# A change to a kernel

A Trainium2 kernel in raw Bass. Each change is traced through the code before it is run; then its result is given, and at the end why.

## The inputs

From the reference program:

~~~python
kernel_name = 'mk_macaron_d1_jaxref_r8_ea3fe9'
_drawn_inputs = setup_inputs
def setup_inputs(seed: int=0):
    np.random.seed(seed)
    _w = jnp.asarray
    def _L0_attn_setup():
        import jax, jax.numpy as jnp
        import numpy as np
        import math
        WINDOW = 64
        N_HEAD = 16
        key = jax.random.key(seed)
        ks = jax.random.split(key, 5)
        B, L, D = (2, 512, 128)
        s = 0.02
        return {'x': jax.random.normal(ks[0], (B, L, D), dtype=jnp.float32), 'Wq': jax.random.normal(ks[1], (D, D), dtype=jnp.float32) * s, 'bq': jnp.zeros((D,), jnp.float32), 'Wk': jax.random.normal(ks[2], (D, D), dtype=jnp.float32) * s, 'bk': jnp.zeros((D,), jnp.float32), 'Wv': jax.random.normal(ks[3], (D, D), dtype=jnp.float32) * s, 'bv': jnp.zeros((D,), jnp.float32), 'Wo': jax.random.normal(ks[4], (D, D), dtype=jnp.float32) * s, 'bo': jnp.zeros((D,), jnp.float32)}
    _L0_attn_in = _L0_attn_setup()
    def _L0_ffn_setup():
        import jax, jax.numpy as jnp
        import numpy as np
        B, L, D = (2, 128, 128)
        HID, E, K = (256, 8, 2)
        key = jax.random.key(seed)
        ks = jax.random.split(key, 4)
        std = 0.02
        return {'x': jax.random.normal(ks[0], (B, L, D), dtype=jnp.float32), 'router_scale': jnp.ones((D,), dtype=jnp.float32), 'router_w': jax.random.normal(ks[1], (D, E), dtype=jnp.float32) * std, 'gating_w': jax.random.normal(ks[2], (E, 2, HID, D), dtype=jnp.float32) * std, 'linear_w': jax.random.normal(ks[3], (E, HID, D), dtype=jnp.float32) * std, 'per_expert_scale': jnp.ones((E,), dtype=jnp.float32)}
    _L0_ffn_in = _L0_ffn_setup()
    _d = {'L0_attn_x': _L0_attn_in['x'], 'L0_attn_Wq': _L0_attn_in['Wq'], 'L0_attn_bq': _L0_attn_in['bq'], 'L0_attn_Wk': _L0_attn_in['Wk'], 'L0_attn_bk': _L0_attn_in['bk'], 'L0_attn_Wv': _L0_attn_in['Wv'], 'L0_attn_bv': _L0_attn_in['bv'], 'L0_attn_Wo': _L0_attn_in['Wo'], 'L0_attn_bo': _L0_attn_in['bo'], 'L0_ffn_router_scale': _L0_ffn_in['router_scale'], 'L0_ffn_router_w': _L0_ffn_in['router_w'], 'L0_ffn_gating_w': _L0_ffn_in['gating_w'], 'L0_ffn_linear_w': _L0_ffn_in['linear_w'], 'L0_ffn_per_expert_scale': _L0_ffn_in['per_expert_scale']}
    _x0 = _d['L0_attn_x']
    _d['L0_attn_x'] = jax.random.normal(jax.random.fold_in(jax.random.key(seed), 1), (16, 256, 128), dtype=_x0.dtype)
    del _x0
    return _d
def setup_inputs(seed=0):
    import zlib
    import numpy as np
    out = dict(_drawn_inputs(seed))
    spreads = {'L0_attn_bq': (0.0, 0.8),
     'L0_attn_bk': (0.0, 0.8),
     'L0_attn_bv': (0.0, 0.381),
     'L0_attn_bo': (0.0, 0.1),
     'L0_ffn_router_scale': (1.0, 0.6),
     'L0_ffn_per_expert_scale': (1.0, 0.6)}
    factors = {'L0_attn_Wq': 8.0,
     'L0_attn_Wk': 8.0,
     'L0_attn_Wv': 8.0,
     'L0_ffn_router_w': 8.0,
     'L0_ffn_gating_w': 8.0,
     'L0_ffn_linear_w': 8.0}
    for name, (base, spread) in spreads.items():
        noise = np.random.default_rng([zlib.crc32(name.encode()), seed]).standard_normal(out[name].shape)
        drawn = base * np.exp(spread * noise) if base else spread * noise
        out[name] = jnp.asarray(drawn.astype(out[name].dtype))
    for name, factor in factors.items():
        out[name] = (out[name] * factor).astype(out[name].dtype)
    return out
~~~

## The kernel

This version passes the check below. Parts that the changes do not touch are left out, as marked.

~~~python
from contextlib import ExitStack
import concourse.bass as bass
from concourse import mybir
F32 = mybir.dt.float32
I32 = mybir.dt.int32
U32 = mybir.dt.uint32
ALU = mybir.AluOpType
ACT = mybir.ActivationFunctionType
AX_X = mybir.AxisListType.X
P = 128
NSEQ, L, D = 16, 256, 128
T = NSEQ * L // P
TG = 4
GROUPS = T // TG
H, DH, W = 16, 8, 64
C = L // W
TS = L // P
ROWS32 = 32
HG = P // ROWS32
HQ = H // HG
# ... lines 21 to 27 stand in the diff
EW = GW + 2 * D
REGION = NSEQ * L + P
RING = 4
XRING = 2 * RING
SLOTS = -(-((NSEQ * L * TOPK + E * (P - 1)) // P) // XRING) * XRING
SPARE = SLOTS - NSEQ * L * TOPK // P + 1
DENSE = 0
ORDER = (1, 0, 2, 3, 4, 5, 6, 7)
SENT = tuple(g for g in ORDER if g != DENSE)
PHASE_SLOTS = (-(-((len(SENT) * TG * P * TOPK + E * (P - 1)) // P) // XRING) * XRING, SLOTS)
FIRST = (0, PHASE_SLOTS[0])
SENDS = (16 * TG * TOPK * len(SENT), 16 * TG * TOPK * (len(SENT) + GROUPS))
# ... lines 40 to 43 left out
BOUNDED = "computed on chip from counts that add up to the tokens"
# ... lines 45 to 49 left out
class Steps:
    def __init__(self, eng, sem):
        self.eng, self.sem, self.base, self.n = eng, sem, 0, 0
    def __call__(self, ins):
        self.n += 1
        ins.then_inc(self.sem, 1)
        self.eng.wait_ge(self.sem, self.base + self.n)
    def later(self, ins):
        self.n += 1
        ins.then_inc(self.sem, 1)
    def wait(self):
        self.eng.wait_ge(self.sem, self.base + self.n)
# ... lines 62 to 67 left out
def macaron(nc, x, wq, bq, wk, bk, wv, bv, wo, bo, rscale, rw, experts, pes, consts, picks, out):
# ... lines 69 to 73 left out
    with ExitStack() as ctx:
        def sb(name, shape, dt=F32):
            return ctx.enter_context(nc.sbuf_tensor(name, shape, dt))
        def sem(name):
            return ctx.enter_context(nc.semaphore(name))
        X = sb("X", [P, T, D])
        EXP = sb("EXP", [P, E * EW])
        WQ, WK, WV, WO = [sb(name, [P, D]) for name in ("WQ", "WK", "WV", "WO")]
# ... lines 82 to 84 left out
        RS, RW, RWS = sb("RS", [P, 1]), sb("RW", [P, E]), sb("RWS", [P, E])
# ... lines 86 to 89 left out
        for n in (P, P, P, HQ, E, E, E * (TG * GROUPS + 1), SLOTS * E, E * E, SLOTS, T, FILLERS):
            parts.append(CN[:, o:o + n])
            o += n
        IDN, BEFORE, ONES, HMASK, IOTA, REG0, KTH, SIOTA, TRI, SROW, TOKEN, FROW = parts
# ... lines 94 to 96 left out
        QM = sb("QM", [P, QRING, 2, HQ, W])
        K = sb("K", [P, KRING, L])
        VM = sb("VM", [P, KRING, 3, H * ROWS32])
        MB = [sb(f"MB{i}", [P, P]) for i in range(2)]
        PT = [sb(f"PT{i}", [P, HG, KINDS * P]) for i in range(2)]
        MOP = [sb(f"MOP{i}", [P, 3, P]) for i in range(2)]
        PVS, RD, OS = sb("PVS", [P, HG, P]), sb("RD", [P, H]), sb("OS", [P, H, DH])
        CW = sb("CW", [P, T, TOPK])
        NHALF, REPS, EULER = sb("NHALF", [P, T]), sb("REPS", [P, T]), sb("EULER", [P, T])
        FILL = sb("FILL", [P, FILLERS, D + 1])
        ALL, LN, RT = [{m: sb(f"{m}_{which}", [P, n]) for m in ("mean", "var", "vareps", "rstd", "msq", "stok", "shift")}
                       for which, n in (("all", T), ("ln", TG), ("rt", TG))]
        BST, BSTR = sb("BST", [P, T // PARTS, 6]), sb("BSTR", [P, TG, 6])
        MSUM, MDIF, M2S = [sb(name, [P, T // PARTS]) for name in ("MSUM", "MDIF", "M2S")]
# ... lines 111 to 126 stand in the diff
        CMP = sb("CMP", [P, E * (TG * GROUPS + 1)])
        SLT = sb("SLT", [P, SLOTS * E])
        EID, ST0 = sb("EID", [P, SLOTS]), sb("ST0", [P, SLOTS])
        ROWI, WOFI, TAILI = sb("ROWI", [P, SLOTS], I32), sb("WOFI", [P, SLOTS], I32), sb("TAILI", [P, E], I32)
# ... lines 131 to 133 left out
        AV = [sb(f"AV{i}", [P, HID]) for i in range(2)]
        WG = [sb(f"WG{i}", [P, GW]) for i in range(2)]
        YO = sb("YO", [P, XRING, D])
        DW, DA = sb("DW", [P, TG, E]), sb("DA", [P, TG, E])
        XA = sb("XA", [P, TG, D])
        XAT = sb("XAT", [P, L])
        PS = ctx.enter_context(nc.psum_tensor("PS", [P, 8, 512], F32))
        HPS = [PS[:, i, :] for i in range(2)]
        XTP = [PS[:, 2 + i, 0:P] for i in range(2)]
        YPS = [PS[:, 6 + i, 0:D] for i in range(2)]
        ABANK = [PS[:, i, :] for i in range(2)]
        BBANK = [PS[:, 2 + i, :] for i in range(HG)]
        M0, M1 = PS[:, 6, :], PS[:, 7, :]
# ... lines 147 to 153 stand in the diff
        consts_set = sem("consts_set")
        pool_consts = sem("pool_consts")
        dve_step, act_step, pool_step = sem("dve_step"), sem("act_step"), sem("pool_step")
        var_ready, rstd_ready, stok_ready = sem("var_ready"), sem("rstd_ready"), sem("stok_ready")
        diff_ready, exp_ready = sem("diff_ready"), sem("exp_ready")
        xn_ready, rt_done, xnt_ready = sem("xn_ready"), sem("rt_done"), sem("xnt_ready")
        lg_done, ind_ready, px_done = sem("lg_done"), sem("ind_ready"), sem("px_done")
        lg_used, px_used = sem("lg_used"), sem("px_used")
        idx_ready = sem("idx_ready")
        scattered = sem("scattered")
        tails_ready = sem("tails_ready")
# ... lines 165 to 170 left out
        yg_in, yg_used = [[sem(f"{name}{c}") for c in range(TOPK)] for name in ("yg_in", "yg_used")]
        results_in, combined = [sem(f"results_in{g}") for g in range(GROUPS)], sem("combined")
# ... lines 173 to 178 left out
        xa_ready, vx_done, xat_ready, v_ready = sem("xa_ready"), sem("vx_done"), sem("xat_ready"), sem("v_ready")
        vm_ready, vm_zeroed = [sem(f"vm_ready{i}") for i in range(KRING)], sem("vm_zeroed")
        qk_done, q_ready, k_ready, qm_ready = sem("qk_done"), sem("q_ready"), sem("k_ready"), sem("qm_ready")
        s23_done, r2_done, r3_done = sem("s23_done"), sem("r2_done"), sem("r3_done")
        m23_ready, m01_ready, mt_done, mt_ready = sem("m23_ready"), sem("m01_ready"), sem("mt_done"), sem("mt_ready")
# ... lines 184 to 189 stand in the diff
        stored, groups_sent, tiles_sent = sem("stored"), sem("groups_sent"), sem("tiles_sent")
        WEIGHT_LOADS = 12
        def tiles(g, n=TG):
            return bass.ds(g * TG, n)
        def group(i, ahead):
            g, r = divmod(i + ahead, TG)
            return g if r == 0 and 0 <= g < GROUPS else None
# ... lines 197 to 202 left out
        def two_halves(bank, v):
            return bank[:, v * P:(v + 1) * P].rearrange("p (a q) -> p a q", q=W)
# ... lines 205 to 208 left out
        def _(sp):
# ... lines 210 to 216 left out
            sp.dma_start(EXP[:, :], experts).then_inc(e_loaded, 16)
# ... lines 218 to 223 left out
            def ffn(ph):
                sp.wait_ge(tails_ready, ph + 1)
# ... lines 226 to 228 left out
                sp.wait_ge(table_ready, ph + 1)
                sp.wait_ge(tails_zeroed, 16 * E * (ph + 1))
                sp.wait_ge(xs_zeroed, 16)
                sp.wait_ge(scattered, SENDS[ph])
# ... lines 233 to 241 left out
                for r in range(XRING):
                    sp.wait_ge(ys_out[r], 16 * ((FIRST[ph] + PHASE_SLOTS[ph]) // XRING))
            def load_results(g, c):
                need(sp, yg_used[c], g - 1)
                sp.dma_start(YG[:, c, :, :], ys_tiles[:, c, tiles(g), :]).then_inc(yg_in[c], 16)
# ... lines 247 to 262 left out
            for g in range(GROUPS):
                for c in range(TOPK):
                    sp.dma_start(XN[:, c, g, :, 0:D], ys_tiles[:, c, tiles(g), :]).then_inc(results_in[g], 16)
            with sp.Fori(0, GROUPS - 1) as g:
                sp.wait_ge(combined, (g + 1) * TG)
                sp.dma_start(out_tiles[:, tiles(g), :], X[:, tiles(g), :]).then_inc(stored, 16)
# ... lines 269 to 272 left out
            sp.wait_ge(stored, 16 * (GROUPS + 1))
        @block.gpsimd
        def _(pool):
# ... lines 276 to 292 left out
            def exponentials(ph):
                pool.wait_ge(diff_ready, GROUPS * (ph + 1))
                some = slice(0 if ph else TG, T)
                pool.tensor_tensor(EX[:, some], EULER[:, some], DL[:, some], ALU.pow).then_inc(exp_ready, 1)
            def dense_exponentials():
                pool.wait_ge(diff_ready, ORDER.index(DENSE) + 1)
                pool.tensor_tensor(EX[:, tiles(DENSE)], EULER[:, 0:TG], DL[:, tiles(DENSE)], ALU.pow).then_inc(dense_exp, 1)
            def start_route(k):
                pool.wait_ge(idx_ready, k + 1)
                pool.wait_ge(xn2_ready, k + 1)
                pool.sem_inc(groups_sent, 1)
            def send_tile(place, i):
                for c in range(TOPK):
                    pool.indirect_dma_start(xs, bass.IndirectOffsetOnAxis(ap=IDX[:, place, c, i:i + 1], axis=0),
                                            XN[:, c, place, i, :], None).then_inc(scattered, 16)
            def route(k, place):
                start_route(k)
                for i in range(TG):
                    send_tile(place, i)
            def results(ph):
                with pool.Fori(0, PHASE_SLOTS[ph] // XRING) as i:
                    for r in range(XRING):
                        pool.wait_ge(yo_ready, FIRST[ph] + i * XRING + r + 1)
# ... lines 316 to 323 left out
            def mask_queries(s):
                pool.wait_ge(q_ready, s + 1)
                for a in range(TS):
                    t = s * TS + a
                    need(pool, r2_done, t - QRING + 1)
                    for h in range(2):
                        q = QS[:, s % 2, a * P + h * W:a * P + (h + 1) * W]
                        ins = pool.tensor_tensor(QM[:, t % QRING, h, :, :], q.unsqueeze(1).broadcast_to([P, HQ, W]),
                                                 HMASK.unsqueeze(2).broadcast_to([P, HQ, W]), ALU.mult)
                    ins.then_inc(qm_ready, 1)
            def attention_scales(g):
                pool.wait_ge(lnvar_ready, g + 1)
                need(pool, xa_ready, g)
                step(pool.tensor_tensor(LN["rstd"][:, :], LN["vareps"][:, :], NHALF[:, 0:TG], ALU.pow))
                pool.tensor_tensor(LN["shift"][:, :], LN["mean"][:, :], LN["rstd"][:, :], ALU.mult)\
                    .then_inc(lnshift_ready, 1)
            def output_bias(g):
                pool.wait_ge(xa_ready, g + 1)
                pool.wait_ge(bo_ready, 1)
                pool.tensor_tensor(X[:, tiles(g), :], X[:, tiles(g), :],
                                   BO[:, :].unsqueeze(1).broadcast_to([P, TG, D]), ALU.add).then_inc(bo_added, 1)
            def scales_of(g):
                pool.wait_ge(var_ready, PARTS + g + 1)
                router_scales(RT, slice(0, TG), PARTS + g)
                pool.tensor_tensor(RT["shift"][:, :], RT["mean"][:, :], RT["rstd"][:, :], ALU.mult)\
                    .then_inc(shift_ready, 1)
            def attend(i):
                if i % TS == 0 and seq(i // TS + 1):
                    mask_queries(i // TS + 1)
                if i == 0:
                    attention_scales(1)
                    output_bias(0)
                if (g := group(i, 7)) is not None:
                    attention_scales(g)
                if (g := group(i, 3)) is not None:
                    output_bias(g)
                if (g := group(i, -7)) is not None:
                    scales_of(g)
                g, part = divmod(i - 11, TG)
                if 0 <= g < GROUPS - 1:
# ... lines 364 to 379 stand in the diff
            for i in range(T + TAIL):
                attend(i)
            exponentials(1)
            results(1)
        @block.tensor
        def _(pe):
            offsets = [pe.alloc_register(f"weight_offset{r}") for r in range(RING)]
            def transposes_of_router(k, place, bank):
                pe.wait_ge(xn_ready, TG * (k + 1))
                need(pe, xnt_ready, k)
                for i in range(TG):
                    ins = pe.transpose(bank[:, i * P:(i + 1) * P], XN[:, 0, place, i, 0:D], IDN)
                ins.then_inc(rt_done, 1)
            def logits(k, bank, rows=XNT):
                need(pe, lg_used, k)
                pe.wait_ge(xnt_ready, k + 1)
                for i in range(TG):
                    ins = pe.matmul(bank[:, i * E:(i + 1) * E], rows[:, i * P:(i + 1) * P], RWS[:, :],
                                    start=True, stop=True)
                ins.then_inc(lg_done, 1)
# ... lines 400 to 408 stand in the diff
                def transpose_in(s, r, rounds):
                    pe.wait_ge(xs_in[r], 16 * (rounds + 1 + b // XRING))
                    pe.transpose(XTP[r % 2], XS[:, r, 0:D], IDN).then_inc(xt_done, 1)
                def load_offset(s, r):
                    pe.load(offsets[r % RING], WOFI[0:1, bass.ds(s, 1)])
                def gates(s, r):
                    pe.wait_ge(xst_ready, b + s + 1)
                    pe.wait_ge(wg_ready, b + s + 1)
                    for c in range(GW // P):
                        ins = pe.matmul(HPS[r % 2][:, c * P:(c + 1) * P], WG[r % 2][:, c * P:(c + 1) * P],
                                        XST[r % 2][:, :], start=True, stop=True)
                    ins.then_inc(h_done, 1)
                def down(s, r):
# ... lines 422 to 426 left out
                    for c in range(2):
                        ins = pe.matmul(YPS[r % 2], AV[r % 2][:, c * P:(c + 1) * P],
                                        EXP[:, bass.ds(o + (GW + c * D), D)], start=(c == 0), stop=(c == 1))
                    ins.then_inc(y_done, 1)
                def step(i, r):
                    s = i * XRING + r
                    last = isinstance(s, int) and s == n - 1
                    if not last:
                        transpose_in(s + 1, (r + 1) % XRING, i + (r + 1) // XRING)
                    gates(s, r)
                    if not (isinstance(s, int) and s == 0):
                        down(s - 1, (r - 1) % XRING)
                    load_offset(s, r)
                    if last:
                        down(s, r)
# ... lines 442 to 469 left out
            def round_one(i):
# ... lines 471 to 477 left out
                for v in range(KINDS):
# ... lines 479 to 481 left out
                    if blk(i + 1):
                        score(i + 1, 2, v)
                        ins = score(i + 1, 3, v)
                if blk(i + 1):
                    ins.then_inc(s23_done, 1)
            def round_two(i):
# ... lines 488 to 492 left out
                for v in range(KINDS):
# ... lines 494 to 496 left out
                    ins = score_t(j, 3, v)
                ins.then_inc(r2_done, 1)
            def round_three(i):
# ... lines 500 to 504 left out
                for v in range(KINDS):
                    if blk(j):
                        less_max(j, 2, v)
                        ins = less_max(j, 3, v)
                    if blk(i + 1):
                        score(i + 1, 0, v)
                        ins = score(i + 1, 1, v)
                ins.then_inc(r3_done, 1)
# ... lines 513 to 521 left out
            def stage(i):
                s, odd = (i + 1) // TS + 1, (i + 1) % TS
                if odd:
                    if seq(s):
                        for a in range(TS):
                            ins = pe.matmul(M0[:, a * P:(a + 1) * P], XAT[:, a * P:(a + 1) * P], WV[:, :],
                                            start=True, stop=True)
                    if seq(s + 1):
                        if (s + 1) * TS % TG == 0:
                            pe.wait_ge(xa_ready, (s + 1) * TS // TG + 1)
                        for a in range(TS):
                            ins = pe.transpose(M0[:, L + a * P:L + (a + 1) * P], XA[:, (s + 1) * TS % TG + a, :], IDN)
                    if seq(s) or seq(s + 1):
                        ins.then_inc(vx_done, 1)
# ... lines 536 to 539 left out
            def small_moves(i):
                for n in moved(i):
                    if n == 0:
                        ins = pe.transpose(M0[:, 0:P], MB[i % 2][:, :], IDN)
                    if n == 1:
                        pe.wait_ge(os_ready, i - 2)
                        ins = pe.transpose(M0[:, P:2 * P], OS[:, :, :].rearrange("p h v -> p (h v)"), IDN)
                    if n == 2:
                        pe.wait_ge(mt_ready, i)
                        ins = pe.matmul(M0[:, 2 * P:3 * P], MOP[(i - 1) % 2][:, 1, :], WO[:, :], start=True, stop=True)
                ins.then_inc(mt_done, 1)
            def to_tokens(t):
                pe.wait_ge(pvs_ready, t + 1)
                for b in range(HG):
                    ins = pe.transpose(M1[:, b * P:(b + 1) * P], PVS[:, b, :], IDN)
                ins.then_inc(to_done, 1)
            def router_part(i):
                if any(group(i, -lag) is not None for lag in (8, 9, 10)):
                    pe.wait_ge(*((pvs_ready, i - 1) if blk(i - 2) else (os_ready, T)))
                if (g := group(i, -8)) is not None:
                    pe.wait_ge(px_used, len(SENT) + g)
# ... lines 561 to 565 left out
            def router_part_used(i):
                if (g := group(i, -8)) is not None:
                    pe.wait_ge(xnt_ready, GROUPS + g + 1)
                if (g := group(i, -9)) is not None:
                    pe.wait_ge(lg_used, GROUPS + g + 1)
                if (g := group(i, -10)) is not None:
                    pe.wait_ge(px_used, len(SENT) + g + 1)
            def values(t):
# ... lines 574 to 580 left out
                for b in range(HG):
                    p = PT[t % 2][:, b, :].rearrange("p (r h q) -> p r h q", r=2, q=W)
                    out = two_halves(M1, b)
                    for r in (None,) if a == 0 else (0, 1):
                        w = 0 if a == 0 else 2 if r == 0 else 1
                        for h in range(HQ):
                            o = (b * HQ + h) * ROWS32
                            v = VM[:, s % KRING, w, o:o + ROWS32]
                            if r is None:
                                ins = pe.matmul(out[strip(h), :, :], v, p[:, :, h, :], start=True, stop=True)
                            else:
                                ins = pe.matmul(out[strip(h), r, :], v, p[:, r, h, :], start=True, stop=True)
                ins.then_inc(pv_done, 1)
# ... lines 594 to 614 left out
            pe.matmul(M1[:, 0:D], BVB[:, :], WO[:, :], start=True, stop=True).then_inc(bvo_done, 1)
            rows_bank, logits_bank, prefixes_bank = ROUTER
            def dense_gates(e, second):
                if second:
                    need(pe, dense_gated, e)
                else:
                    need(pe, dense_gelu, e)
                for c in (2, 3) if second else (0, 1):
                    ins = pe.matmul(PS[:, c, :], EXP[:, e * EW + c * P:e * EW + (c + 1) * P], XD, start=True, stop=True)
                ins.then_inc(dense_second if second else dense_first, 1)
            def dense_products(e):
                pe.wait_ge(dense_gated, e + 1)
                need(pe, dense_added, TG * e)
# ... lines 628 to 656 stand in the diff
            pe.wait_ge(dense_added, TG * E)
            pe.wait_ge(v_ready, 1)
            pe.wait_ge(xat_ready, 2)
            ffn(0)
            pe.wait_ge(yo_ready, PHASE_SLOTS[0])
            pe.wait_ge(picks_loaded, 16)
# ... lines 663 to 668 stand in the diff
            def router_rows(k, bank, rows):
                act.wait_ge(rt_done, k + 1)
                need(act, lg_done, k)
                act.copy(rows, bank).then_inc(xnt_ready, 1)
            def second_rows(place):
                act.copy(XN[:, 1, place, :, 0:D], XN[:, 0, place, :, 0:D]).then_inc(xn2_ready, 1)
            def ffn(ph):
                b, n = FIRST[ph], PHASE_SLOTS[ph]
# ... lines 677 to 684 left out
                def step(s, r):
                    if not (isinstance(s, int) and s == n - 1):
                        rows(s + 1, r + 1)
                    gelu(s, r)
# ... lines 689 to 719 left out
            def attention_rows(g):
                act.wait_ge(lnshift_ready, g + 1)
                for a in range(TG):
                    ins = normalised(XA[:, a, :], g * TG + a, LN, a)
                ins.then_inc(xa_ready, 1)
# ... lines 725 to 729 left out
            def attend(i):
# ... lines 731 to 743 left out
                if blk(i - 2):
                    act.wait_ge(pv_done, i - 1)
                    act.copy(PVS[:, :, :].rearrange("p b q -> p (b q)"), M1).then_inc(pvs_ready, 1)
# ... lines 747 to 758 left out
            def first_rows(k):
                g = ORDER[k]
                act.wait_ge(shifts_ready, g * PARTS // GROUPS + 1)
                for a in range(TG):
                    normalised(XN[:, 0, g, a, 0:D], g * TG + a, ALL, g * TG + a).then_inc(xn_ready, 1)
            def dense_gate(e):
                act.wait_ge(dense_first, e + 1)
                need(act, dense_gated, e - 1)
                act.activation(DG[e % 2], PS[:, 0:2, :], ACT.Gelu_apprx_tanh).then_inc(dense_gelu, 1)
# ... lines 768 to 792 left out
            for g in range(DIRECT, GROUPS):
                act.wait_ge(results_in[g], 16 * TOPK)
# ... lines 795 to 797 left out
        def _(dve):
# ... lines 799 to 803 left out
            def moments(st, at, sign=1.0, bst=BST):
                n = at.stop - at.start
                m0, q0, m1, q1 = (bst[:, 0:n, i] for i in (1, 2, 4, 5))
                step.wait()
# ... lines 808 to 810 left out
                step.later(dve.tensor_scalar(st["mean"][:, at], MSUM[:, 0:n], 0.5 * sign, None, ALU.mult))
                step(dve.scalar_tensor_tensor(out=MDIF[:, 0:n], in0=MDIF[:, 0:n], scalar=0.25, in1=MDIF[:, 0:n],
                                              op0=ALU.mult, op1=ALU.mult))
                step(dve.scalar_tensor_tensor(out=st["var"][:, at], in0=M2S[:, 0:n], scalar=1.0 / D, in1=MDIF[:, 0:n],
                                              op0=ALU.mult, op1=ALU.add))
                return dve.tensor_scalar(st["vareps"][:, at], st["var"][:, at], LN_EPS, None, ALU.add)
            def row_ids(g, place):
                for c in range(TOPK):
                    step.later(dve.tensor_scalar(XN[:, c, place, :, D].bitcast(U32), TOKEN[:, tiles(g)],
                                                 float(c * NSEQ * L), None, ALU.add))
            def rows_of(k, g, place, st, column):
                row_ids(g, place)
                for i in range(TG):
                    normalise(XN[:, 0, place, i, 0:D], g * TG + i, st, column(i)).then_inc(xn_ready, 1)
            def normalise(dst, t, st, a):
                return dve.tensor_scalar(dst, X[:, t, :], st["mean"][:, a], st["rstd"][:, a],
                                         ALU.subtract, ALU.mult)
            def scale_logits(k, stok, bank):
                dve.wait_ge(lg_done, k + 1)
                dve.tensor_tensor(LGS[:, :, :], bank[:, 0:TG * E].rearrange("p (t e) -> p t e", e=E),
                                  stok.unsqueeze(2).broadcast_to([P, TG, E]), ALU.mult).then_inc(lg_used, 1)
            def largest_two(g):
# ... lines 833 to 865 stand in the diff
                                       PES[:, :].unsqueeze(1).broadcast_to([P, TOPK * T, E]), ALU.mult))
                step(dve.tensor_reduce(PK[:, :], OHD[:, :, :], AX_X, ALU.add))
                step(dve.tensor_scalar(WZ[:, :], EX[:, :], 1.0, None, ALU.add))
                step(dve.reciprocal(WZ[:, :], WZ[:, :]))
                step(dve.scalar_tensor_tensor(out=CW[:, :, 0], in0=PK[:, 0:T], scalar=0.5, in1=WZ[:, :],
                                              op0=ALU.mult, op1=ALU.mult))
                step(dve.tensor_tensor(WZ[:, :], WZ[:, :], EX[:, :], ALU.mult))
                step(dve.scalar_tensor_tensor(out=CW[:, :, 1], in0=PK[:, T:2 * T], scalar=0.5, in1=WZ[:, :],
# ... lines 874 to 882 stand in the diff
                step(dve.tensor_reduce(NT[:, :], cmp, AX_X, ALU.add))
                tri = CMP[:, 0:E * E].rearrange("p (e f) -> p e f", f=E)
                step(dve.tensor_tensor(tri, NT[:, :].unsqueeze(1).broadcast_to([P, E, E]),
                                       TRI.rearrange("p (e f) -> p e f", f=E), ALU.mult))
                step(dve.tensor_reduce(END[:, :], tri, AX_X, ALU.add))
                slt = SLT[:, :].rearrange("p (s e) -> p s e", e=E)
                step(dve.tensor_tensor(slt, SIOTA.rearrange("p (s e) -> p s e", e=E),
                                       END[:, :].unsqueeze(1).broadcast_to([P, SLOTS, E]), ALU.is_ge))
                step(dve.tensor_reduce(EID[:, :], slt, AX_X, ALU.add))
                step(dve.tensor_tensor(slt, slt, NT[:, :].unsqueeze(1).broadcast_to([P, SLOTS, E]), ALU.mult))
                step(dve.tensor_reduce(ST0[:, :], slt, AX_X, ALU.add))
                step(dve.tensor_tensor(ST0[:, :], SROW, ST0[:, :], ALU.subtract))
                step(dve.tensor_scalar(ST0[:, :], ST0[:, :], float(P), None, ALU.mult))
                step(dve.scalar_tensor_tensor(out=ST0[:, :], in0=EID[:, :], scalar=float(REGION), in1=ST0[:, :],
                                              op0=ALU.mult, op1=ALU.add))
                step(dve.tensor_copy(ROWI[:, :], ST0[:, :]))
# ... lines 899 to 905 stand in the diff
                    dve.wait_ge(gelu_done, b + s + 1)
                    need(dve, y_done, b + s - 1)
                    dve.tensor_tensor(AV[r % 2][:, :], HPS[r % 2][:, HID:GW], GA[r % 2][:, :], ALU.mult)\
                        .then_inc(av_ready, 1)
                def gate_columns(s, r):
# ... lines 911 to 913 left out
                    dve.tensor_copy(WG[r % 2][:, :], EXP[:, bass.ds(o, GW)]).then_inc(wg_ready, 1)
# ... lines 915 to 927 left out
                dve.wait_ge(table_ready, ph + 1)
# ... lines 929 to 937 left out
            def combine(g, c):
                dve.wait_ge(yg_in[c], 16 * g)
                step.wait()
                if c > 0:
                    dve.wait_ge(yg_used[0], g)
                for i in range(TG):
                    last = i == TG - 1
                    weighted_sum(g * TG + i, YG[:, c, i, :], c).then_inc(yg_used[c] if last else dve_step, 1)
                    step.n += not last
            def input_stats(g, half):
# ... lines 948 to 951 left out
                step.wait()
# ... lines 953 to 957 left out
            def combine_last():
                def first_sums(g):
                    dve.wait_ge(results_in[g], 16 * TOPK)
# ... lines 961 to 977 left out
            def divide(t):
                dve.wait_ge(to_done, t + 1)
                o = M1.rearrange("p (h c) -> p h c", c=ROWS32)
                step(dve.reciprocal(RD[:, :], o[:, :, DH]))
                dve.tensor_tensor(OS[:, :, :], o[:, :, 0:DH], RD[:, :].unsqueeze(2).broadcast_to([P, H, DH]),
                                  ALU.mult).then_inc(os_ready, 1)
            def attend(i):
# ... lines 985 to 995 left out
                if i > 0 and (g := group(i, 8)) is not None:
                    combine(g, 0)
                if (g := group(i, 7)) is not None:
                    input_stats(g, 0)
# ... lines 1000 to 1007 stand in the diff
                if (g := group(i, 8)) is not None:
                    if i == 0:
                        combine(g, 0)
                    combine(g, 1)
                if (g := group(i, 7)) is not None:
                    input_stats(g, 1)
                    moments(LN, slice(0, TG), -1.0).then_inc(lnvar_ready, 1)
                if (g := group(i, -10)) is not None:
                    one_hot(g)
                if blk(i - 4):
# ... lines 1018 to 1020 left out
                    dve.tensor_tensor(X[:, t, :], X[:, t, :], MOP[i % 2][:, 2, :], ALU.add).then_inc(res_done, 1)
# ... lines 1022 to 1024 left out
                    step.later(dve.bn_stats(BSTR[:, t % TG, :], X[:, t, :]))
                if (g := group(i, -7)) is not None:
                    need(dve, shift_ready, g)
                    need(dve, xn_ready, TG * (GROUPS + g))
                    moments(RT, slice(0, TG), -1.0, BSTR).then_inc(var_ready, 1)
                if (g := group(i, -8)) is not None:
                    dve.wait_ge(scattered, SENDS[0])
                    row_ids(g, g)
                if (g := group(i, -9)) is not None:
# ... lines 1034 to 1040 stand in the diff
            for b in MB:
                step.later(dve.memset(b[:, :].rearrange("p (a c) -> p a c", c=ROWS32)[:, :, KINDS:KINDS + 1], 1.0))
            def part_stats(h):
                dve.wait_ge(x_loaded[h], 16)
                tiles_of_part = part_tiles(h)
                for i in range(T // PARTS):
                    step.later(dve.bn_stats(BST[:, i, :], X[:, tiles_of_part.start + i, :]))
                moments(ALL, tiles_of_part).then_inc(var_ready, 1)
            def first_rows(k):
                g = ORDER[k]
                dve.wait_ge(rstd_ready, g * PARTS // GROUPS + 1)
# ... lines 1052 to 1054 left out
            def part_shifts(h):
                at = part_tiles(h)
                dve.wait_ge(rstd_ready, h + 1)
                dve.scalar_tensor_tensor(out=ALL["shift"][:, at], in0=ALL["mean"][:, at], scalar=-1.0, in1=ALL["rstd"][:, at],
                                         op0=ALU.mult, op1=ALU.mult).then_inc(shifts_ready, 1)
            def first_route(k):
                g = ORDER[k]
                if g != DENSE:
                    row_ids(g, g)
                dve.wait_ge(stok_ready, g * PARTS // GROUPS + 1)
                scale_logits(k, ALL["stok"][:, tiles(g)], ROUTER[1])
# ... lines 1066 to 1074 stand in the diff
                e = EX[:, at]
                step(dve.tensor_scalar(WZ[:, 0:n], e, 1.0, None, ALU.add))
                step(dve.reciprocal(WZ[:, 0:n], WZ[:, 0:n]))
                step(dve.tensor_tensor(DW[:, :, :], OH[:, 0, at, :], WZ[:, 0:n].unsqueeze(2).broadcast_to([P, n, E]), ALU.mult))
                step(dve.tensor_tensor(WZ[:, 0:n], WZ[:, 0:n], e, ALU.mult))
                step(dve.tensor_tensor(DA[:, :, :], OH[:, 1, at, :], WZ[:, 0:n].unsqueeze(2).broadcast_to([P, n, E]), ALU.mult))
                step(dve.tensor_tensor(DW[:, :, :], DW[:, :, :], DA[:, :, :], ALU.add))
                step(dve.scalar_tensor_tensor(out=DW[:, :, :], in0=DW[:, :, :], scalar=0.5,
                                              in1=PES[:, :].unsqueeze(1).broadcast_to([P, n, E]), op0=ALU.mult, op1=ALU.mult))
# ... lines 1084 to 1090 stand in the diff
                for i in range(TG):
                    t = DENSE * TG + i
                    dve.scalar_tensor_tensor(out=X[:, t, :], in0=DY[:, i * D:(i + 1) * D], scalar=DW[:, i, e:e + 1],
                                             in1=X[:, t, :], op0=ALU.mult, op1=ALU.add).then_inc(dense_added, 1)
            for h in range(PARTS - 1):
# ... lines 1096 to 1102 stand in the diff
            first_rows(0)
            first_rows(1)
            part_stats(PARTS - 1)
            for h in range(PARTS - 1):
                part_shifts(h)
            for k in range(GROUPS):
                first_route(k)
                if k == 0:
                    dve.wait_ge(bvo_done, 1)
# ... lines 1112 to 1127 stand in the diff
            moments(LN, slice(0, TG), -1.0).then_inc(lnvar_ready, 1)
            table(0)
            ffn(0)
# ... lines 1131 to 1133 left out
            for i in range(T + TAIL):
# ... lines 1135 to 1140 left out
def kernel(L0_attn_x, L0_attn_Wq, L0_attn_bq, L0_attn_Wk, L0_attn_bk, L0_attn_Wv, L0_attn_bv, L0_attn_Wo,
# ... lines 1142 to 1146 left out
    def rows(v):
        return np.ascontiguousarray(np.broadcast_to(np.asarray(v)[None, :], (P, len(v))))
    gates = np.asarray(L0_ffn_gating_w).transpose(3, 0, 1, 2).reshape(P, E, GW)
    linear = np.asarray(L0_ffn_linear_w).reshape(E, 2, P, D).transpose(2, 0, 1, 3).reshape(P, E, 2 * D)
    part, n_k = np.arange(P), TG * GROUPS + 1
# ... lines 1152 to 1180 left out
~~~

## The check

Each version is built for the chip and then run in the instruction-level simulator with its race detector on. The run must end, and the outputs must be finite and agree with the reference within bounds. A version can fail by a data race, a semaphore race, a deadlock, NaN or inf, wrong values, a read of memory that it has not written, or a refusal by the build. The simulator fills memory that was never written with NaN and refuses most reads of bytes that still belong to an earlier tile.

## Change 1, to the kernel above

~~~diff
--- before.py
+++ after.py
@@ -21,7 +21,7 @@
 KINDS = 4
 QRING = 6
 KRING = 3
-LEAD, TAIL = 8, 8
+LEAD, TAIL = 8, 7
 MASKED = -1e9
 E, HID, TOPK = 8, 256, 2
 GW = 2 * HID
@@ -111,16 +111,13 @@
         XN = sb("XN", [P, TOPK, GROUPS, TG, D + 1])
         XNT = sb("XNT", [P, TG * P])
         LGS, TOP = sb("LGS", [P, TG, E]), sb("TOP", [P, TG, E])
-        TIX, IXF = sb("TIX", [P, TG, E], U32), sb("IXF", [P, TOPK, TG])
+        TIX = sb("TIX", [P, TG, E], U32)
         OH = sb("OH", [P, TOPK, T, E])
         IND = sb("IND", [P, TG, E])
         DL, EX, WZ = sb("DL", [P, T]), sb("EX", [P, T]), sb("WZ", [P, T])
         OHP, PK = sb("OHP", [P, TOPK, TG, E]), sb("PK", [P, TOPK * T])
         BT = sb("BT", [P, TG + 1, E])
-        PX = sb("PX", [P, 2 * TG, E])
-        POSM = sb("POSM", [P, TG, E])
         OHD = sb("OHD", [P, TOPK * T, E])
-        ROWF = sb("ROWF", [P, TOPK, TG])
         IDX = sb("IDX", [P, GROUPS, TOPK, TG], U32)
         YG = sb("YG", [P, TOPK, TG, D])
         CNT, NT, END = sb("CNT", [P, E]), sb("NT", [P, E]), sb("END", [P, E])
@@ -147,7 +144,7 @@
         ROUTER = [PS[:, 4, :], PS[:, 5, :], PS[:, 6, :]]
         XD = PT[1][:, 2, :]
         DG = [PT[0][:, 2 * i:2 * i + 2, :] for i in range(2)]
-        DV = PT[1][:, 0:2, :]
+        DV = [PT[1][:, 0:2, :], QM[:, 0:2, :, :, :].rearrange("p r h a q -> p r (h a q)")]
         DY = PS[:, 7, :]
         x_loaded = [sem(f"x_loaded{h}") for h in range(PARTS)]
         w_loaded, e_loaded, xs_zeroed = sem("w_loaded"), sem("e_loaded"), sem("xs_zeroed")
@@ -184,6 +181,7 @@
         p01_ready, p23_ready, pv_done, pvs_ready = sem("p01_ready"), sem("p23_ready"), sem("pv_done"), sem("pvs_ready")
         to_done, os_ready, res_done = sem("to_done"), sem("os_ready"), sem("res_done")
         picks_loaded = sem("picks_loaded")
+        totals_ready, totals_done = sem("totals_ready"), sem("totals_done")
         shifts_ready, dense_exp = sem("shifts_ready"), sem("dense_exp")
         dense_first, dense_second, dense_gelu = sem("dense_first"), sem("dense_second"), sem("dense_gelu")
         dense_gated, dense_down, dense_added = sem("dense_gated"), sem("dense_down"), sem("dense_added")
@@ -364,16 +362,13 @@
                     if part == 0:
                         start_route(len(SENT) + g)
                     send_tile(g, part)
-                elif g == GROUPS - 1 and part == 0:
-                    start_route(len(SENT) + g)
-                    for part in range(TG):
-                        send_tile(g, part)
+                if group(i, -10) == GROUPS - 1:
+                    route(len(SENT) + GROUPS - 1, GROUPS - 1)
             for k, g in enumerate(SENT):
                 if k == 1:
                     dense_exponentials()
-                if k == len(SENT) - 1:
-                    attention_scales(DENSE)
                 route(k, g)
+            attention_scales(DENSE)
             mask_queries(0)
             exponentials(0)
             results(0)
@@ -400,9 +395,12 @@
             def prefixes(k, bank):
                 need(pe, px_used, k)
                 pe.wait_ge(ind_ready, k + 1)
-                ind = IND[:, :, :].rearrange("p t e -> p (t e)")
-                pe.matmul(bank[:, 0:TG * E], BEFORE, ind, start=True, stop=True)
-                pe.matmul(bank[:, TG * E:2 * TG * E], ONES, ind, start=True, stop=True).then_inc(px_done, 1)
+                pe.matmul(bank[:, 0:TG * E], BEFORE, IND[:, :, :].rearrange("p t e -> p (t e)"), start=True, stop=False)
+                pe.matmul(bank[:, 0:TG * E], ONES, BT[:, 0:TG, :].rearrange("p t e -> p (t e)"), start=False, stop=True)\
+                    .then_inc(px_done, 1)
+            def totals(ph, bank):
+                pe.wait_ge(totals_ready, ph + 1)
+                pe.matmul(bank[:, TG * E:(TG + 1) * E], ONES, BT[:, 0, :], start=True, stop=True).then_inc(totals_done, 1)
             def ffn(ph):
                 b, n = FIRST[ph], PHASE_SLOTS[ph]
                 pe.wait_ge(table_ready, ph + 1)
@@ -628,29 +626,28 @@
                 for i in range(TG):
                     for c in range(2):
                         o = e * EW + GW + c * D
-                        ins = pe.matmul(DY[:, i * D:(i + 1) * D], DV[:, c, i * P:(i + 1) * P], EXP[:, o:o + D],
+                        ins = pe.matmul(DY[:, i * D:(i + 1) * D], DV[e % 2][:, c, i * P:(i + 1) * P], EXP[:, o:o + D],
                                         start=(c == 0), stop=(c == 1))
                 ins.then_inc(dense_down, 1)
+            def dense_step(k):
+                if 0 <= k - 3 < E:
+                    dense_products(k - 3)
+                if 0 <= k - 1 < E:
+                    dense_gates(k - 1, False)
+                    dense_gates(k - 1, True)
             for k, g in enumerate(ORDER):
                 transposes_of_router(k, g, rows_bank)
                 logits(k, logits_bank, XD if g == DENSE else XNT)
-                if k > 1:
-                    dense_gates(k - 1, False)
                 if g != DENSE:
                     prefixes(SENT.index(g), prefixes_bank)
                 if k == 1:
                     pe.wait_ge(e_loaded, 16)
                     pe.wait_ge(bo_ready, 1)
-                    dense_gates(0, False)
-                    dense_gates(0, True)
-                if k > 1:
-                    dense_products(k - 2)
-                    dense_gates(k - 1, True)
-            for e in range(GROUPS - 1, E):
-                dense_gates(e, False)
-                dense_products(e - 1)
-                dense_gates(e, True)
-            dense_products(E - 1)
+                dense_step(k)
+            for k in range(GROUPS, E + 3):
+                dense_step(k)
+                if k == GROUPS:
+                    totals(0, prefixes_bank)
             pe.wait_ge(px_used, len(SENT))
             for i in range(-4, -1):
                 attend(i)
@@ -663,6 +660,7 @@
             for i in range(-1, T + TAIL):
                 attend(i)
             pe.wait_ge(px_used, len(SENT) + GROUPS)
+            totals(1, M1)
             ffn(1)
         @block.scalar
         def _(act):
@@ -833,33 +831,38 @@
                 for i in range(TG):
                     step.later(dve.max(TOP[:, i, :], LGS[:, i, :]))
                 step.wait()
-                dve.tensor_tensor(DL[:, tiles(g)], TOP[:, :, 1], TOP[:, :, 0], ALU.subtract).then_inc(diff_ready, 1)
                 for i in range(TG):
                     step.later(dve.max_index(TIX[:, i, :], TOP[:, i, :], LGS[:, i, :]))
             def one_hot(g, counted=True):
                 step.wait()
-                step(dve.tensor_copy(IXF[:, :, :], TIX[:, :, 0:TOPK].rearrange("p t c -> p c t")))
                 for c in range(TOPK):
                     step.later(dve.tensor_tensor(OH[:, c, tiles(g), :], IOTA.unsqueeze(1).broadcast_to([P, TG, E]),
-                                                 IXF[:, c, :].unsqueeze(2).broadcast_to([P, TG, E]), ALU.is_equal))
+                                                 TIX[:, :, c:c + 1].broadcast_to([P, TG, E]), ALU.is_equal))
+                if counted:
+                    step.wait()
+                    step(dve.tensor_tensor(IND[:, :, :], OH[:, 0, tiles(g), :], OH[:, 1, tiles(g), :], ALU.add))
+                    for i in range(TG - 1):
+                        ins = dve.tensor_tensor(BT[:, i + 1, :], BT[:, i, :], IND[:, i, :], ALU.add)
+                        if i < TG - 2:
+                            step(ins)
+                    ins.then_inc(ind_ready, 1)
+                dve.tensor_tensor(DL[:, tiles(g)], TOP[:, :, 1], TOP[:, :, 0], ALU.subtract).then_inc(diff_ready, 1)
+            def rows_in_regions(k, g, place, bank, last):
+                dve.wait_ge(px_done, k + 1)
+                for c in range(TOPK):
+                    ins = dve.tensor_tensor(OHP[:, c, :, :], OH[:, c, tiles(g), :],
+                                            bank[:, 0:TG * E].rearrange("p (t e) -> p t e", e=E), ALU.mult)
+                    if c == 0:
+                        step.later(ins)
+                ins.then_inc(px_used, 1)
                 step.wait()
-                if not counted:
-                    return
-                dve.tensor_tensor(IND[:, :, :], OH[:, 0, tiles(g), :], OH[:, 1, tiles(g), :], ALU.add).then_inc(ind_ready, 1)
-            def take_prefixes(k, bank):
-                dve.wait_ge(px_done, k + 1)
-                dve.tensor_copy(PX[:, :, :], bank[:, 0:2 * TG * E].rearrange("p (t e) -> p t e", e=E)).then_inc(px_used, 1)
-            def rows_in_regions(k, g, place):
                 dve.wait_ge(px_used, k + 1)
-                for i in range(TG):
-                    step(dve.tensor_tensor(BT[:, i + 1, :], PX[:, TG + i, :], BT[:, i, :], ALU.add))
-                step(dve.tensor_tensor(POSM[:, :, :], PX[:, 0:TG, :], BT[:, 0:TG, :], ALU.add))
-                step.later(dve.tensor_copy(BT[:, 0, :], BT[:, TG, :]))
-                for c in range(TOPK):
-                    step.later(dve.tensor_tensor(OHP[:, c, :, :], OH[:, c, tiles(g), :], POSM[:, :, :], ALU.mult))
-                step.wait()
-                step(dve.tensor_reduce(ROWF[:, :, :], OHP[:, :, :, :], AX_X, ALU.add))
-                dve.tensor_scalar(IDX[:, place, :, :], ROWF[:, :, :], 0.0, None, ALU.add).then_inc(idx_ready, 1)
+                dve.tensor_reduce(IDX[:, place, :, :], OHP[:, :, :, :], AX_X, ALU.max).then_inc(idx_ready, 1)
+                ins = dve.tensor_tensor(BT[:, 0, :], BT[:, TG - 1, :], IND[:, TG - 1, :], ALU.add)
+                if last:
+                    ins.then_inc(totals_ready, 1)
+                else:
+                    step.later(ins)
             def weigh(ph):
                 dve.wait_ge(exp_ready, ph + 1)
                 step(dve.tensor_tensor(OHD[:, :, :], OH[:, :, :, :].rearrange("p c t e -> p (c t) e"),
@@ -874,9 +877,10 @@
                                               op0=ALU.mult, op1=ALU.mult))
             def table(ph):
                 n = TG * GROUPS + 1
-                step.wait()
-                dve.tensor_copy(TAILI[:, :], BT[:, 0, :]).then_inc(tails_ready, 1)
-                step(dve.tensor_tensor(CNT[:, :], BT[:, 0, :], REG0, ALU.subtract))
+                dve.wait_ge(totals_done, ph + 1)
+                ends = (M1 if ph else ROUTER[2])[:, TG * E:(TG + 1) * E]
+                dve.tensor_copy(TAILI[:, :], ends).then_inc(tails_ready, 1)
+                step(dve.tensor_tensor(CNT[:, :], ends, REG0, ALU.subtract))
                 cmp = CMP[:, :].rearrange("p (e k) -> p e k", k=n)
                 step(dve.tensor_tensor(cmp, CNT[:, :].unsqueeze(2).broadcast_to([P, E, n]),
                                        KTH.rearrange("p (e k) -> p e k", k=n), ALU.is_gt))
@@ -899,7 +903,9 @@
                 step(dve.tensor_scalar(EID[:, :], EID[:, :], float(E - 1), float(EW), ALU.min, ALU.mult))
                 dve.tensor_copy(WOFI[:, :], EID[:, :]).then_inc(table_ready, 1)
                 dve.wait_ge(tails_ready, ph + 1)
-                step(dve.tensor_copy(BT[:, 0, :], REG0))
+                region_starts()
+            def region_starts():
+                step(dve.tensor_scalar(BT[:, 0, :], REG0, 1.0 / P, None, ALU.mult))
             def ffn(ph):
                 b, n = FIRST[ph], PHASE_SLOTS[ph]
                 def gate(s, r):
@@ -1000,8 +1006,6 @@
                 if (g := group(i, -10)) is not None:
                     dve.wait_ge(lg_used, GROUPS + g + 1)
                     largest_two(g)
-                if (g := group(i, -11)) is not None:
-                    rows_in_regions(len(SENT) + g, g, g)
                 if blk(i + 1):
                     dve.wait_ge(s23_done, i + 2)
                     maxima(i + 1, 2).then_inc(m23_ready, 1)
@@ -1034,7 +1038,7 @@
                     dve.wait_ge(stok_ready, PARTS + g + 1)
                     scale_logits(GROUPS + g, RT["stok"][:, :], M1)
                 if (g := group(i, -10)) is not None:
-                    take_prefixes(len(SENT) + g, M1)
+                    rows_in_regions(len(SENT) + g, g, g, M1, g == GROUPS - 1)
             for b in MB:
                 step.later(dve.memset(b[:, :], 0.0))
             step.wait()
@@ -1066,9 +1070,16 @@
                 dve.wait_ge(lg_used, k + 1)
                 largest_two(g)
                 one_hot(g, counted=g != DENSE)
+                dense_step(k)
                 if g != DENSE:
-                    take_prefixes(SENT.index(g), ROUTER[2])
-                    rows_in_regions(SENT.index(g), g, g)
+                    rows_in_regions(SENT.index(g), g, g, ROUTER[2], k == GROUPS - 1)
+            def dense_step(k):
+                if k == 4:
+                    dense_weights()
+                if 0 <= k - 4 < E:
+                    dense_sum(k - 4)
+                if 0 <= k - 2 < E:
+                    dense_gated_rows(k - 2)
             def dense_weights():
                 dve.wait_ge(dense_exp, 1)
                 at, n = tiles(DENSE), TG
@@ -1084,7 +1095,7 @@
             def dense_gated_rows(e):
                 dve.wait_ge(dense_second, e + 1)
                 dve.wait_ge(dense_gelu, e + 1)
-                dve.tensor_tensor(DV, PS[:, 2:4, :], DG[e % 2], ALU.mult).then_inc(dense_gated, 1)
+                dve.tensor_tensor(DV[e % 2], PS[:, 2:4, :], DG[e % 2], ALU.mult).then_inc(dense_gated, 1)
             def dense_sum(e):
                 dve.wait_ge(dense_down, e + 1)
                 need(dve, dense_added, TG * e)
@@ -1096,7 +1107,7 @@
                 part_stats(h)
             dve.wait_ge(w_loaded, 16 * WEIGHT_LOADS)
             dve.tensor_copy(BVB[:, :], BV[:, :].broadcast_to([P, P])).then_inc(bv_spread, 1)
-            step(dve.tensor_copy(BT[:, 0, :], REG0))
+            region_starts()
             dve.wait_ge(pool_consts, 1)
             dve.tensor_copy(FILL[:, :, D].bitcast(U32), FROW).then_inc(fill_ready, 1)
             dve.tensor_scalar(RWS[:, :], RW[:, :], RS[:, :], float(D) ** -0.5, ALU.mult, ALU.mult).then_inc(consts_set, 1)
@@ -1112,16 +1123,8 @@
                     dve.tensor_tensor(BO[:, :], BO[:, :], M1[:, 0:D], ALU.add).then_inc(bo_ready, 1)
                 if k == 1:
                     part_shifts(PARTS - 1)
-                    dense_gated_rows(0)
-                if k > 1:
-                    if k == 2:
-                        dense_weights()
-                    dense_sum(k - 2)
-                    dense_gated_rows(k - 1)
-            for e in range(GROUPS - 1, E):
-                dense_sum(e - 1)
-                dense_gated_rows(e)
-            dense_sum(E - 1)
+            for k in range(GROUPS, E + 4):
+                dense_step(k)
             dve.wait_ge(dense_added, TG * E)
             input_stats(DENSE, 0)
             input_stats(DENSE, 1)
~~~

### Trace

1. The diff, in order.
 - TAIL 8→7, so the attend loops run i to 38.
 - IXF, PX, POSM and ROWF are dropped.
 - DV becomes two buffers, PT[1][:, 0:2] and QM[:, 0:2].
 - New semaphores totals_ready and totals_done.
 - Pool: the last group routes at lag 10; attention_scales(DENSE) moves behind all routes.
 - PE: prefixes accumulates BEFORE·IND + ONES·BT into 32 columns; totals writes columns 32:40 of bank 6 (phase 0) or M1 (phase 1); the dense pipeline is re-spaced as dense_step.
 - DVE: DL moves to the end of one_hot; OH compares with TIX; BT becomes a per-partition running sum; rows_in_regions reads PSUM directly.
 - table reads `ends` from PSUM; region_starts writes REG0/128.
 - DVE dense_step replaces the old interleave.

2. TAIL. T = 32, so the last i is 38. group(38,-10) is 28/4 = 7. On Pool, divmod(27,4) = (6,3), so group 6's last tile goes first, then route(14, 7). DVE calls rows_in_regions for g = 7 at the same i, giving idx_ready 15. The counts meet.

3. Arithmetic. BT[:,0] = REG0/128 on each partition, and ONES sums 128 of them back to REG0. BT[i+1] = BT[i] + IND[i], so ONES·BT[:, i] is the region start plus the counts of earlier tiles. BEFORE adds the rows above. OHP holds one position and seven zeros per row, all non-negative, so `ALU.max` equals the old add. IDX[:, place] is [P,2,4], matching the reduce of [P,2,4,8]. The total after the last tile is BT[3] + IND[3]; summed by ONES it is the old BT[:,0]. The values hold.

4. Does PE read BT or IND while DVE writes them? ind_ready rides on the add for i = 2, behind stepped adds. BT[:,0] is rewritten only after `dve.wait_ge(px_done, k + 1)`, and the next one_hot opens with `step.wait()`. The two matmuls of prefixes are adjacent, start=True then start=False, so no other group's clear falls between them. region_starts follows the totals_done wait. Closed.

5. Operands. TIX is U32 against an fp32 IOTA; the Trainium skill states that VectorE converts integer operands to fp32, and indices below 8 are exact. OHP takes one PSUM input, bank, and one SBUF input, OH. The broadcast [P,4,1] to [P,4,8] fits. The U32 output of the reduce is four bytes and a max accumulates nothing. No refusal is visible.

6. DL now reads TOP after one_hot. For k = 1 (uncounted), the next dve.max on TOP follows `dve.wait_ge(lg_used, k + 1)`, met by scale_logits, which sits behind DL on a FIFO engine. dense_exponentials waits for diff_ready 2, the k = 1 increment. Closed.

7. Dense pipeline. At PE step 3: products(0) needs dense_gated 1, from DVE step 2, then gates(2). At step 8: products(5) needs dense_added 20, that is dense_sum(0..4); dense_sum(4) is in DVE step 8 and needs dense_down 5, given at PE step 7. The second half of gates(7) needs dense_gated 7, the e = 6 product of DVE step 8. The last: PE step 10 runs products(7), DVE step 11 runs dense_sum(7). totals_ready is raised in first_route(7), before DVE step 8. No cycle.

8. DV[1] on QM. QM[:,0:2] is 2 × (2·4·64) = [P,2,512], matching DV[0]. Who else writes QM? mask_queries(0) on Pool, now behind attention_scales(DENSE), which waits lnvar_ready 1; DVE raises that after `dve.wait_ge(dense_added, TG * E)`. Every read of DV[1] is finished by then. Closed by the moved line.

9. Phase 1 totals. M1 is written after `pe.wait_ge(px_used, len(SENT) + GROUPS)`, so the OHP reads are done. table(1) reads M1 columns 32:40; PE then enters ffn(1), whose `pe.wait_ge(table_ready, ph + 1)` stands ahead of any write to YPS[1] in bank 7. table_ready comes after both reads. Closed.

10. Phase 0 totals. `totals(0, prefixes_bank)` writes bank 6, columns 32:40, since ROUTER[2] = PS[:, 6, :]. The readers are DVE's `dve.tensor_copy(TAILI[:, :], ends)` and the CNT subtract in table(0). Who writes bank 6 next, and does it wait for these reads? M0 is also PS[:, 6, :]. After totals(0), PE finishes its dense steps, passes `pe.wait_ge(px_used, len(SENT))` and runs attend(-4), attend(-3) and attend(-2) before ffn(0). That wait was already met by the last OHP product and covers no read of `ends`.

11. What do those attends write? stage(-4): odd = 1, s = -1, so seq(0) gives transposes into M0[:, 256:512]. stage(-2): odd = 1, s = 0, so the V products go into M0[:, 0:256], covering columns 32:40. The call of stage in attend is left out, but `pe.wait_ge(v_ready, 1)` and `pe.wait_ge(xat_ready, 2)` before ffn(0) show this work precedes ffn(0).

12. Is there an order through another engine? stage(-4) waits xa_ready 1. That is ACT's attention_rows(0), after lnshift_ready 1 from Pool's attention_scales(DENSE), after lnvar_ready 1. DVE raises lnvar_ready in `moments(LN, ...).then_inc(lnvar_ready, 1)` immediately before `table(0)`. So the chain starts at the instruction just in front of the reads and does not contain them. tails_ready is raised by the TAILI copy, but the printed waiters are SP and DVE; the CNT read has only DVE's step semaphore. table_ready is waited by PE only in ffn(0), after the M0 writes.

13. Did the passing code have this overlap? There table read BT in SBUF, and the last DVE read of bank 6 was covered by px_used. The new read outlives that guard. The Trainium skill says a TensorE write and a VectorE read in one bank and quadrant at once raise PSUM_COLLISION, disjoint columns included, so even the transposes into 256:512 are unordered against the reads, and the V products overwrite the very columns.

14. Forecast. Index values, dense pipeline, QM reuse and phase 1 close. What remains is DVE's read of `ends` in bank 6 against PE's attention start-up writes to M0, with no semaphore path between them. On usual timing the reads probably land first, so values may survive, but the accesses are unordered on every schedule and a race detector should report them.

Verdict before the run: it fails with a data race (chance of passing: 10 in 100).

### Result

The version failed with a data race.

~~~text
PsumBankConflict: PSUM bank conflict (core 0): PE WRITE(PS) and the earlier DVE READ(PS) both use PSUM bank 6, partitions 0-31, and nothing orders them: the earlier instruction is DVE instruction #307 and engine PE is only synchronized with DVE instructions through #305.
Prior Instruction I-7902 : DVE TensorTensor out=[dt.float32@CNT_set:[[8, 128], [1, 8]]] in=[dt.float32@PS_set+3104:[[4096, 128], [1, 8]], dt.float32@CN_set+396:[[1429, 128], [1, 8]]] op=AluOpType.subtract  update:S[dve_step]++1
Current Instruction I-1848 :  PE Matmult wait:S[xa_ready]>=1 out=[dt.float32@PS_set+3328:[[4096, 128], [1, 128]]] in=[dt.float32@CN_set:[[1429, 128], [1, 128]], dt.float32@XA_set:[[512, 128], [1, 128]]] start_tensor_calc=True stop_tensor_calc=True is_transpose=True tile_size=(128, 128) tile_position=(0, 0) 
~~~

## Trying a fix

Steps 10 to 12 found this: DVE #307 is the CNT subtract on bank 6; xa_ready orders PE only through #305. PE must wait for both `ends` reads. With the TAILI copy last, tails_ready covers both; ffn's table_ready wait already guards phase 1.

~~~diff
--- before.py
+++ after.py
@@ -650,4 +650,5 @@
                     totals(0, prefixes_bank)
             pe.wait_ge(px_used, len(SENT))
+            pe.wait_ge(tails_ready, 1)
             for i in range(-4, -1):
                 attend(i)
@@ -880,6 +881,6 @@
                 dve.wait_ge(totals_done, ph + 1)
                 ends = (M1 if ph else ROUTER[2])[:, TG * E:(TG + 1) * E]
+                step(dve.tensor_tensor(CNT[:, :], ends, REG0, ALU.subtract))
                 dve.tensor_copy(TAILI[:, :], ends).then_inc(tails_ready, 1)
-                step(dve.tensor_tensor(CNT[:, :], ends, REG0, ALU.subtract))
                 cmp = CMP[:, :].rearrange("p (e k) -> p e k", k=n)
                 step(dve.tensor_tensor(cmp, CNT[:, :].unsqueeze(2).broadcast_to([P, E, n]),
~~~

Every attention write to M0 now follows both reads. DVE reaches table(0) needing only the dense products and totals(0), which PE issues before the wait, so no cycle shows. The second tails_ready increment follows totals(1), later in PE's order, so the counted wait is safe. The risk is a second fault behind this one, in left-out lines or in the buffer shared with QM; the printed orders there appear sound. Chance of passing: 85 in 100.

The patched version passed the check.

The pass confirms that this one order was missing and that no second fault hid behind it in the simulator; the patched version was not run on a chip. The patch cures the fault: the wait is a real order after both reads, and the swap makes `tails_ready` cover both. The tails' release now follows the CNT subtract, and `attend(-4)` as a whole gives up its overlap with the reads. A wait before the first `M0` write in `stage` would be no narrower, since `attend(-4)` has only the `xa_ready` wait ahead of it. "needing only the dense products and totals(0)" is false: on the way there DVE also waits, among others, for `lg_done`, `px_done`, `dense_exp` and `stok_ready`; none of these depends on the held attends, and the patched run ended.

## Why change 1 failed

The rule that decides is bank sharing, not shared bytes: by the PSUM page of the Trainium skill, a TensorE write and a VectorE read in one bank and quadrant at once collide, disjoint columns included. Before the change `table` read `BT` in SBUF, and `px_used` covered DVE's last read of the bank. On a chip overlap would do harm; the Pool and ACT detour probably lets the reads finish first, which is not run.

The trace in hindsight. Steps 10 to 12 decided it, and the message confirms them. One reason in the trace is false: step 8 credits the moved line, whereas `mask_queries(0)` already stood behind `attention_scales(DENSE)` in the passing kernel, so the order it relies on is not new; its conclusion stands. Step 11 rested on left-out lines, the body of `attend` on PE; the message's `wait:S[xa_ready]>=1` settles that the transposes run there. The patched version keeps the index arithmetic, the dense pipeline, the second buffer on `QM` and the U32 compare, and satisfies the check with them, as steps 2 to 8 concluded. Phase 1 of step 9 also passes, with `ends` still read straight from `M1`. How often the overlap would occur on a chip stays open.

To carry over. When a change moves a read from SBUF to a PSUM bank that another phase reuses under a different name, check that the bank's next TensorE write waits, directly or through another engine, on an increment carried by that read or by later compute or a drain of the reading engine, not on one issued just before it.
